# A change to a kernel

A Trainium2 kernel in raw Bass. Each change is traced through the code before it is run; then its result is given, and at the end why.

## The inputs

The reference program's inputs, by name, type and shape:

~~~text
x: float32 [4, 256, 128]
cond_1024: float32 [4, 128]
L0_cond_W_mod: float32 [128, 768]
L0_cond_b_mod: float32 [768]
L0_cond_W_qkv: float32 [128, 3072]
L0_cond_W_out: float32 [1024, 128]
L0_cond_b_out: float32 [128]
L0_cond_W1: float32 [128, 512]
L0_cond_b1: float32 [512]
L0_cond_W2: float32 [512, 128]
L0_cond_b2: float32 [128]
L1_cond_w_norm1: float32 [128]
L1_cond_t1_w1: float32 [128, 128]
L1_cond_t1_b1: float32 [128]
L1_cond_t1_w2: float32 [128, 256]
L1_cond_t1_b2: float32 [256]
L1_cond_w_norm2: float32 [128]
L1_cond_t2_w1: float32 [128, 128]
L1_cond_t2_b1: float32 [128]
L1_cond_t2_w2: float32 [128, 256]
L1_cond_t2_b2: float32 [256]
L1_cond_wq: float32 [128, 128]
L1_cond_bq: float32 [128]
L1_cond_wk: float32 [128, 128]
L1_cond_bk: float32 [128]
L1_cond_wv: float32 [128, 128]
L1_cond_bv: float32 [128]
L1_cond_wo: float32 [128, 128]
L1_cond_bo: float32 [128]
L1_cond_w_gate: float32 [128, 512]
L1_cond_w_up: float32 [128, 512]
L1_cond_w_down: float32 [512, 128]
L2_cond_wi: float32 [128, 128]
L2_cond_ni: float32 [128]
L2_cond_wf: float32 [128, 128]
L2_cond_nf: float32 [128]
L2_cond_wg: float32 [128, 128]
L2_cond_ng: float32 [128]
L2_cond_wo: float32 [128, 128]
L2_cond_no_: float32 [128]
L2_cond_gn: float32 [128]
L2_cond_wm1: float32 [1024, 128]
L2_cond_nm1: float32 [128]
L2_cond_wm2: float32 [128, 512]
L2_cond_nm2: float32 [512]
L2_cond_wa0: float32 [128, 128]
L2_cond_na0: float32 [128]
L2_cond_wa1: float32 [1152, 128]
L2_cond_na1: float32 [128]
L2_cond_wa2: float32 [128, 576]
L2_cond_na2: float32 [576]
L2_cond_wa3: float32 [768, 128]
L2_cond_ba3: float32 [768]
L2_cond_na3: float32 [128]
L2_cond_wr: float32 [768]
L2_cond_wa4: float32 [768, 768]
L2_cond_ba4: float32 [768]
L2_cond_na4: float32 [768]
L3_cond_norm_g: float32 [128]
L3_cond_norm_b: float32 [128]
L3_cond_Wq: float32 [128, 128]
L3_cond_bq: float32 [128]
L3_cond_Wk: float32 [128, 128]
L3_cond_bk: float32 [128]
L3_cond_Wv: float32 [128, 128]
L3_cond_bv: float32 [128]
L3_cond_emb_W: float32 [128, 256]
L3_cond_emb_b: float32 [256]
L3_cond_sn_g: float32 [128]
L3_cond_sn_b: float32 [128]
L3_cond_out_W: float32 [128, 128]
L3_cond_out_b: float32 [128]
~~~

## The kernel

This version passes the check below. Parts that the changes do not touch are left out, as marked.

~~~python
import concourse.bass as bass
import numpy as np
from concourse import mybir
from contextlib import ExitStack
F32 = mybir.dt.float32
BF16 = mybir.dt.bfloat16
F32R = mybir.dt.float32r
ALU = mybir.AluOpType
ACT = mybir.ActivationFunctionType
AX = mybir.AxisListType.X
P = 128
NB, SEQ = 4, 256
QT = SEQ // P
TT_ = NB * QT
TOK = NB * SEQ
H = 16
DH0, DH1 = 64, 8
INNER = H * DH0
FF = 512
# ... lines 20 to 24 left out
    at, n = {}, 0
    for name, size in sizes:
        at[name] = (n, n + size)
        n += size
    return at, n
W0, W0N = columns([("mod", 768), ("qkv", 3 * INNER), ("out", INNER), ("w1", FF), ("w2", FF)])
W1, W1N = columns([("t1w1", P), ("t1w2", 2 * P), ("t2w1", P), ("t2w2", 2 * P), ("qkv", 3 * P), ("wo", P),
# ... lines 32 to 34 left out
W3, W3N = columns([("qkv", 3 * P), ("out", P), ("emb", 2 * P)])
COL, COLN = columns([("c", NB), ("b_mod", 6), ("b1", 4), ("t1b1", 1), ("t1b2", 2), ("t2b1", 1), ("t2b2", 2),
                     ("wn1", 1), ("wn2", 1), ("embb", 2), ("ng", 1), ("nb", 1), ("sng", 1), ("snb", 1), ("bk3", 1)])
ROW, ROWN = columns([("gates", 2 * P), ("b_out", P), ("b2", P), ("bqkv1", 3 * P), ("bo1", P), ("ni", P),
# ... lines 39 to 48 left out
def cond_seq_kernel(nc, x, w0, w1, w2, wa2, w3, col, row, adr, tab, out):
    ctx = ExitStack()
    with ctx:
        sems = {}
        def S(name):
            if name not in sems:
                sems[name] = ctx.enter_context(nc.semaphore(name))
            return sems[name]
        def sb(name, shape, dt=F32):
            return ctx.enter_context(nc.sbuf_tensor(name, shape, dt))
        w0s, w1s, w3s = sb("w0s", [P, W0N]), sb("w1s", [P, W1N]), sb("w3s", [P, W3N])
        w2s = sb("w2s", [P, W2N])
        wa2s = sb("wa2s", [AC, 6 * P])
        cols, rows = sb("cols", [P, COLN]), sb("rows", [P, ROWN])
        adrs = sb("adrs", [NB, ADRN])
        TAB, TABN = columns(TABLES)
        tabs = sb("tabs", [P, TABN])
        ident = tabs[:, slice(*TAB["ident"])]
# ... lines 67 to 69 left out
        def part(t, at, name, a=0, b=None):
            s, e = at[name]
            return t[:, s + a:(e if b is None else s + b)]
        xs = sb("xs", [P, TT_, P])
        xn = sb("xn", [P, TT_, P])
        tab_ = sb("tab_", [P, 2 * TT_, P])
        ta, tb = tab_[:, 0:TT_, :], tab_[:, TT_:2 * TT_, :]
        xT = sb("xT", [P, TOK])
        big = sb("big", [P, 4 * TOK])
# ... lines 79 to 81 left out
        gates = sb("gates", [P, NB, 2, P])
        silu_c = sb("silu_c", [P, NB])
        mod0 = sb("mod0", [P, 6, NB])
        hid1 = sb("hid1", [P, 2, NB])
        ada1 = sb("ada1", [P, 4, NB])
        emb3 = sb("emb3", [P, 2, NB])
# ... lines 88 to 124 left out
        AREA = H * SEQ + 8 * SEQ + QT * INNER + 3 * QT * SEQ + 2 * QT * SEQ + QT * INNER + 8 * SEQ
        area = sb("area", [P, AREA])
        areab = area[:, :].bitcast(BF16)
        qk, turned = views(area[:, LAYER1_END:], (2, 2 * P), (2 * P,))
        mcol, = views(w0s[:, TOK:], (2, QT * P))
        mcol = mcol.rearrange("p s (q c) -> p s q c", q=QT)
        qT, kT, vs, pT = views(area[:, :], (2, 8 * SEQ), (2, 8 * SEQ), (2, QT * INNER), (4, QT * SEQ))
        prob, aT = views(big[:, :], (4, QT * SEQ), (8 * SEQ,))
        more, = views(ta.rearrange("p t d -> p (t d)"), (2, QT * SEQ))
# ... lines 134 to 138 left out
        par, fT, fTm = views(area[:, :], (NB, OUT6), (TOK,), (TT_, P))
        U_AT = NB * OUT6 + TOK + TT_ * P
        u3, = views(area[:, U_AT:], (2, 3 * 4 * P))
        u3 = u3.rearrange("p h (j t d) -> p h j t d", j=3, t=4)
        hidn, = views(area[:, U_AT:], (TT_, FF))
        JUNK_AT = U_AT + TT_ * FF
        junk, qi, qiT, hq, hqT = views(areab[:, 2 * JUNK_AT:], (2, FF), (3, TT_, P), (3, TOK), (QT, FF), (2, 4, P))
        CTX_AT = JUNK_AT + (2 * FF + 2 * 3 * TOK + QT * FF + 2 * 4 * P) // 2
        ctx3, = views(area[:, CTX_AT:], (NB, P))
        NORMS_AT = CTX_AT + NB * P
# ... lines 149 to 154 stand in the diff
        qka = big[:, :].rearrange("p (s i t d) -> p s i t d", s=2, i=2, t=QT)
        junk1, = views(tb[:, 4:8, :].rearrange("p t d -> p (t d)").bitcast(BF16), (2, FF))
        aT1 = [tab_[:, 4 * n:4 * n + 4, :].rearrange("p t d -> p (t d)") for n in range(2)]
        params = adrs[:, 0:OUT6]
        w2q, wa2q = w2s[:, :].bitcast(BF16), wa2s[:, :].bitcast(BF16)
        l2q = w0s[:, :].bitcast(BF16)
# ... lines 161 to 166 stand in the diff
        def two(i):
            return bank[i][:, :].rearrange("p (t d) -> p t d", d=P)
        ADA_NAMES = ["wa0", "wa1", "wa2", "wa3", "wa4"]
        ADA_DEVIATIONS = {"wa0": P, "wa1": P, "wa2": ADA, "wa3": P, "wr": OUT6, "wa4": OUT6}
# ... lines 171 to 175 left out
        NORMS = ["n0a", "n0b", "n1a", "n1b", "n3", "n3y"]
# ... lines 177 to 181 left out
        def half_of(half):
            return range(4 * half, 4 * half + 4)
# ... lines 184 to 187 left out
        PAIRS = NB * H // 2
# ... lines 189 to 226 left out
        NH = NB * H
        ORDER = (0, 2, 4, 6, 1, 3, 5, 7)
        LEAD = 12
        M_LAG, PV_LAG, F_LAG = 10, 18, 34
# ... lines 231 to 305 left out
        G_BANKS = [ring_bank("G", n, 0) for n in range(3)]
# ... lines 307 to 315 left out
        DOWN_BANK = [G_BANKS[1], bank[7]]
# ... lines 317 to 324 left out
        def _(sp):
            sp.dma_start(cols[:, :], col).then_inc(S("col_in"), 16)
            sp.dma_start(xs[:, :, :], x.rearrange("(t p) d -> p t d", p=P)).then_inc(S("x_in"), 16)
            sp.dma_start(part(w0s, W0, "mod"), w0[:, 0:768]).then_inc(S("wmod_in"), 16)
            sp.dma_start(tabs[:, :], tab).then_inc(S("tab_in"), 16)
            sp.dma_start(adrs[:, :], adr).then_inc(S("adr_in"), 16)
            for i in range(3):
                lo, hi = 768 + i * INNER, 768 + (i + 1) * INNER
                sp.dma_start(w0s[:, lo:hi], w0[:, lo:hi]).then_inc(S(("wq0_in", "wk0_in", "wv0_in")[i]), 16)
            sp.dma_start(rows[:, :], row[0, :].partition_broadcast(P)).then_inc(S("row_in"), 16)
            sp.dma_start(w0s[:, 768 + 3 * INNER:W0N], w0[:, 768 + 3 * INNER:W0N]).then_inc(S("w0_in"), 16)
            sp.dma_start(w1s[:, :], w1).then_inc(S("w1_in"), 16)
            sp.dma_start(w3s[:, :], w3).then_inc(S("w3_in"), 16)
            sp.dma_start(w2s[:, :], w2).then_inc(S("w2_in"), 16)
            sp.dma_start(wa2s[:, :], wa2).then_inc(S("w2_in"), 16)
            for half in range(2):
                sp.wait_ge(S("result"), half + 1)
                sp.dma_start(out[half * 512:(half + 1) * 512, :].rearrange("(t p) d -> p t d", p=P),
                             ta[:, half * 4:half * 4 + 4, :]).then_inc(S("out_stored"), 16)
            sp.wait_ge(S("out_stored"), 32)
        @block.gpsimd
        def _(pool):
# ... lines 347 to 377 left out
            pool.wait_ge(S("a0_normed"), NB)
# ... lines 379 to 412 left out
            pool.wait_ge(S("x_ready"), 2)
# ... lines 414 to 432 left out
        def _(act):
            def acti(o, i, f, **kw):
                return nc.scalar.activation(o, i, f, **kw)
            act.wait_ge(S("col_in"), 16)
            acti(silu_c[:, :], part(cols, COL, "c"), ACT.Silu).then_inc(S("silu_c"), 1)
            act.wait_ge(S("adr_in"), 16)
            acti(SRC["wa0"], SRC["wa0"], ACT.Silu).then_inc(S("silu_row"), 1)
            def modulated(tag, half, scale, bias, f=ACT.Identity, src=None):
                act.wait_ge(S("normed_T"), nth(NORMS, tag, half))
                for b in (2 * half, 2 * half + 1):
                    acti(xT[:, b * SEQ:(b + 1) * SEQ], (src or bank[6 + half])[:, (b % 2) * SEQ:(b % 2 + 1) * SEQ],
                         f, scale=scale(b), bias=bias(b)).then_inc(S("xT"), 1)
# ... lines 445 to 452 left out
            act.wait_ge(S("mod0"), 1)
            for half in range(2):
                modulated("n0a", half, lambda b: mod0[:, 1, b:b + 1], lambda b: mod0[:, 0, b:b + 1])
            def take_unit(i):
# ... lines 457 to 462 left out
                elif j >= 8:
                    u = j - 8
                    acti(vs[:, b % 2, u // 2, u % 2 * 512:(u % 2 + 1) * 512], src, ACT.Copy).then_inc(S("a0_qv"), 1)
            def exponents(n):
# ... lines 467 to 469 left out
                for q in range(QT):
                    e = acti(prob[n % SLOTS][:, q, :], bank[n % 4][:, q * SEQ:(q + 1) * SEQ], ACT.Exp,
                             bias=nmax0[:, n % 4, q:q + 1], accum_out=rsum0[:, n % 4, q:q + 1])
                e.then_inc(S("a0_exp"), 1)
            def take_outputs0(p):
                act.wait_ge(S("a0_PV"), p + 1)
                if p == TOTAL_STEP - VALUE_LAG:
                    act.wait_ge(S("wsum_mm"), 1)
                    acti(wclip[:, :], bank[6][:, SEQ:SEQ + len(QUANT)], ACT.Copy).then_inc(S("wsum_out"), 1)
                acti(aT[:, p % 8, :], bank[6][:, 0:SEQ], ACT.Copy).then_inc(S("a0_aT"), 1)
# ... lines 480 to 490 left out
            def signs(u):
# ... lines 492 to 494 left out
                acti((wa2q if name == "wa2" else w2q)[:, 2 * (lo + (0 if name == "wa2" else W2[name][0])):][:, 0:n],
                     rounded_at[u % 2][0:r, 0:n], ACT.Sign, bias=magic[0:r, 1:2]).then_inc(S("wq"), 1)
            def ada_square(name):
                width = ADA_DEVIATIONS[name]
                o = (early4 if name in EARLY else late4)[:, 0:width]
                acti(by_piece(o) if name == "wa2" else o, SRC[name], ACT.Square, accum_out=a4s[:, 2:3]
                     ).then_inc(S("ada_square"), 1)
            def ada(z):
# ... lines 503 to 507 left out
                    ada_square("wa1")
                if z == GATE:
                    act.wait_ge(S("ada_piece"), ada_pieces("wa1") + 2)
                    acti(forget4, gate4, ACT.Exp, scale=-1.0).then_inc(S("ada_exp"), 1)
# ... lines 512 to 517 stand in the diff
                units = step_units(s)
                for i in units[0:1]:
                    take_unit(i)
                if s < PAIRS:
                    exponents(2 * s)
# ... lines 523 to 525 left out
                if s < PAIRS:
                    exponents(2 * s + 1)
                for u in pieces_of(s):
                    signs(u)
                ada(3 * s + 1)
                for i in units[1:]:
                    take_unit(i)
# ... lines 533 to 549 stand in the diff
            modulated("n1a", 0, lambda b: ada1[:, 0, b:b + 1], lambda b: ada1[:, 1, b:b + 1])
            act.wait_ge(S("x_ready"), 2)
            squares("n1a", 1, lambda t: xs[:, t, :], junk1)
            modulated("n1a", 1, lambda b: ada1[:, 0, b:b + 1], lambda b: ada1[:, 1, b:b + 1])
            def high_parts(b):
                for i, x_ in enumerate((ta, tb)):
                    if b >= 2:
                        act.wait_ge(S("a1_part"), 4 * (b - 2) + 2 * (i + 1))
                    acti(hi_of(b, i), x_[:, b * QT:(b + 1) * QT, :].rearrange("p t (h d) -> p (t h) d", d=DH1)
                         .unsqueeze(2).to_broadcast([P, QT * H, 2, DH1]), ACT.Copy).then_inc(S("a1_hi"), 1)
            for b in range(NB + 1):
# ... lines 561 to 563 left out
                if b >= 1:
                    for n in range(4 * (b - 1), 4 * b):
                        act.wait_ge(S("a1_part"), n + 1)
                        acti(part_place(n), bank[6 + n % 2][:, :].rearrange("p (g t) -> p g t", g=2), ACT.Copy
# ... lines 568 to 581 left out
            def take_outputs(half):
                act.wait_ge(S("a1_aTmm"), half + 1)
                acti(aT1[half], (bank[6] if half else ring_bank("T", 0, 0))[:, :], ACT.Copy).then_inc(S("a1_aT"), 1)
            def norm1b(half):
                act.wait_ge(S("x_ready"), 3 + half)
                squares("n1b", half, lambda t: xs[:, t, :], junk1)
            def take_maxima(c):
                act.wait_ge(S("a1_mT"), c + 1)
                if c >= 2:
                    act.wait_ge(S("a1_Z"), 8 * (c - 1))
                acti(mrow[:, c % 2, :], ring_bank("M", c, 0)[:, 0:SEQ], ACT.Copy).then_inc(S("a1_M"), 1)
            def exponents1(n):
# ... lines 594 to 596 left out
                acti(pT1[:, n % 8].rearrange("p k q -> p (k q)"), bank[4 + n % 3][:, :], ACT.Exp
                     ).then_inc(S("a1_exp"), 1)
            def take_values(b):
                act.wait_ge(S("a1_PV"), 4 * b + 4)
                if b >= 2:
# ... lines 602 to 616 stand in the diff
                for k in pieces:
                    act.wait_ge(S("par_mm"), k + 1)
                    acti(par[:, k // 2, k % 2 * 384:(k % 2 + 1) * 384], PAR_BANK[k][:, 0:384], ACT.Copy
                         ).then_inc(S("par"), 1)
            def gate1(u):
                act.wait_ge(S("m1_mm"), 2 * u + 1)
                j, half = u % 4, u // 4
                acti(big[:, j * TOK + half * 512:j * TOK + half * 512 + 512], M1_BANK[2 * u][:, :],
                     ACT.Gelu).then_inc(S("m1_g"), 1)
            act.wait_ge(S("a1_PV"), NH // 4)
# ... lines 627 to 632 left out
            modulated("n1b", 1, lambda b: ada1[:, 2, b:b + 1], lambda b: ada1[:, 3, b:b + 1], src=bank[5])
# ... lines 634 to 658 left out
            def forgets_T(half):
                act.wait_ge(S("h2_fT"), half + 1)
                acti(fT[:, half * 512:half * 512 + 512], bank[half][:, :], ACT.Copy).then_inc(S("h2_fTs"), 1)
# ... lines 662 to 697 left out
            def hidden_turned(t):
                act.wait_ge(S("m2_hqT"), t + 1)
                acti(hqT[:, t % 2, :, :], bankb[t % 2][:, 0:512], ACT.Copy).then_inc(S("m2_hqTs"), 1)
# ... lines 701 to 718 left out
            def values3(half):
                act.wait_ge(S("l3_vmm"), half + 1)
                acti(big[:, half * 512:half * 512 + 512], bank[4 + half][:, :], ACT.Copy).then_inc(S("l3_v"), 1)
            def keys3(half):
                act.wait_ge(S("l3_kmm"), half + 1)
                acti(fT[:, half * 512:half * 512 + 512], bank[half][:, :], ACT.Identity,
                     bias=part(cols, COL, "bk3")).then_inc(S("l3_k"), 1)
# ... lines 726 to 730 left out
            def exp_queries(half):
                act.wait_ge(S("l3_qsub"), half + 1)
                h4 = slice(4 * half, 4 * half + 4)
                acti(ta[:, h4, :], ta[:, h4, :], ACT.Exp).then_inc(S("l3_qexp"), 1)
            def keys_turned(half):
                act.wait_ge(S("l3_kT"), half + 1)
                acti(tb[:, 4 * half:4 * half + 4, :], two(half), ACT.Copy).then_inc(S("l3_kt"), 1)
# ... lines 738 to 747 left out
            for half in range(2):
                act.wait_ge(S("l3_qT"), half + 1)
                acti(xT[:, half * 512:half * 512 + 512], bank[3 + half][:, :], ACT.Copy).then_inc(S("l3_q"), 1)
# ... lines 751 to 753 left out
        def _(pe):
            mm = nc.tensor.matmul
# ... lines 756 to 770 left out
            def normed_T(tag, half, to=None):
                to = (to or bank[6 + half])[:, :].rearrange("p (t d) -> p t d", d=P)
                pe.wait_ge(S("normed"), nth(NORMS, tag, half))
                for t in half_of(half):
                    m = nc.tensor.transpose(to[:, t % 4, :], xn[:, t, :], ident)
                m.then_inc(S("normed_T"), 1)
# ... lines 777 to 779 left out
            def unit(i):
                b, j = i // UNITS, i % UNITS
                if i < 8:
                    pe.wait_ge(S("xT"), (1, 1, 2, 4)[i % 4])
                else:
                    pe.wait_ge(S("xT"), b + 1)
# ... lines 786 to 789 left out
                to, rhs = bank[unit_bank(i)], xT[:, b * SEQ:(b + 1) * SEQ]
# ... lines 791 to 803 left out
            def pair_scores(p):
# ... lines 805 to 807 left out
                if p >= 2:
                    pe.wait_ge(S("a0_exp"), 2 * p - 2)
# ... lines 810 to 858 left out
            def ada_turned(name, s):
                n, r = ADA_SHAPE[name][0:2]
                pe.wait_ge(S("ada_row"), 2 * ADA_NAMES.index(name) + 2)
                pe.wait_ge(S("a0_pT"), min(2 * s - 4, 2 * PAIRS))
                for ch in range(n):
                    m = nc.tensor.transpose(bank[5][0:r, ch * 4:ch * 4 + 4], ada_row(name)[:, ch * r:(ch + 1) * r],
                                            ident[0:NB, 0:NB])
                m.then_inc(S("ada_qT"), 1)
                ada_read[1] = S("ada_qTs"), ADA_NAMES.index(name) + 1
            def ada_into(name, k, to):
# ... lines 869 to 872 left out
                for ch in range(n):
                    m = mm(to[0:NB, 0:hi - lo], a4T[0:r, ch, :], ada_weight(name, ch, lo, hi),
                           start=(ch == 0), stop=(ch == n - 1))
                m.then_inc(S("ada_mm"), 1)
            def ada_product(name, k, s):
                pe.wait_ge(S("a0_pT"), min(2 * s - (4 if ada_bank(k) == 5 else 3), 2 * PAIRS))
                ada_into(name, k, bank[ada_bank(k)])
                ada_read[ada_bank(k) - 4] = S("ada_piece"), ada_pieces(name) + k + 1
            def ada(z):
                for name in EARLY:
                    if z == USE[name] + TURN:
# ... lines 884 to 889 stand in the diff
                units = step_units(s)
                turned_pair = s - TURN_LAG if TURN_LAG <= s < PAIRS + TURN_LAG else None
                if s < PAIRS:
                    pair_scores(s)
                ada(3 * s)
                for i in units[0:1]:
                    unit(i)
                if turned_pair is not None:
                    turn0(2 * turned_pair)
                    turn0(2 * turned_pair + 1)
# ... lines 900 to 946 stand in the diff
                    pe.wait_ge(S("xT"), 2 * NB + t // QT + 1)
                if t == 4:
                    pe.wait_ge(S("x_ready"), 2)
                if t >= 6:
                    pe.wait_ge(S("a1_qkv"), t - 5)
                mm(bank[(t + 2) % 6][:, 0:3 * P], xT[:, t * P:(t + 1) * P], part(w1s, W1, "qkv"), start=True,
                   stop=True).then_inc(S("a1_qkvmm"), 1)
                if t == 3:
                    normed_T("n1a", 1)
            for n in range(4 * NB):
# ... lines 957 to 960 left out
                for g in range(2):
                    for t in range(QT):
                        m = nc.tensor.transpose(bank[6 + n % 2][:, g * SEQ + t * P:g * SEQ + (t + 1) * P],
                                                qka[:, b % 2, i, t, (2 * c + g) * P:(2 * c + g + 1) * P], ident)
# ... lines 965 to 971 left out
            def kept_busy(n, to):
                for _ in range(n):
                    mm(to.rearrange("p (t d) -> p t d", d=P), identb[:, :],
                       identb[:, :].unsqueeze(1).to_broadcast([P, to.shape[1] // P, P]), start=True, stop=True)
            def weave(i):
                for name in LATE:
                    s = i - WEAVE[name]
                    if s == TURN1:
                        n, r = ADA_SHAPE[name][0:2]
                        pe.wait_ge(S("ada_row"), 2 * ADA_NAMES.index(name) + 2)
                        to = ring_enter("AT", ADA_NAMES.index(name), 0)
# ... lines 983 to 989 left out
            def turn_outputs(half):
                pe.wait_ge(S("a1_norm"), 2 * (half + 1))
                to = bank[6] if half else ring_enter("T", 0, 0)
# ... lines 993 to 995 left out
            def outputs(half):
                pe.wait_ge(S("a1_aT"), half + 1)
                to = bank[5] if half else ring_enter("O", 0, 0)
# ... lines 999 to 1005 left out
            def scores1(n):
                to = [ring_enter("S", x, 0) for x in (n, n + 1)]
# ... lines 1008 to 1014 left out
            def turn_maxima(c):
                pe.wait_ge(S("a1_hl"), c + 1)
                to = ring_enter("M", c, 0)
# ... lines 1018 to 1020 left out
            def shifted_scores(n):
# ... lines 1022 to 1025 left out
                for x in (n, n + 1):
                    r, g, at = group_of(x)
                    mm(bank[4 + x % 3][:, :].rearrange("p (k q) -> p k q", k=QT), picks[r, g, :],
                       mrow[r, x // 8 % 2, :].unsqueeze(1).to_broadcast([32, QT, SEQ]), start=True, stop=False)
                for k in range(QT):
                    for x in (n, n + 1):
                        r, g, at = group_of(x)
                        m = mm(bank[4 + x % 3][:, k * SEQ:(k + 1) * SEQ], kaT[r, g, at + k * P:at + (k + 1) * P],
# ... lines 1034 to 1036 left out
            def values1(u, k):
                b, part_ = u // 4, u // 2 % 2
                if k == 0:
                    pe.wait_ge(S("a1_exp"), 4 * u + 4)
                    if u % 4 == 0 and b:
                        pe.wait_ge(S("a1_av"), b)
                for n in range(4 * u, 4 * u + 4):
                    h = head_of(n)
                    j, low = h % 8 // 2, h % 2
                    at = 16 + ((b * QT + k) * H + h) * 32 - 16 * low
                    m = mm(bank[7][32 * j:32 * j + 32, part_ * SEQ:(part_ + 1) * SEQ], vpad[:, at:at + 32],
                           pT1[:, n % 8, k, :], start=(low == 0 and k == 0), stop=(low == 1 and k == QT - 1))
                if k == QT - 1:
                    m.then_inc(S("a1_PV"), 1)
# ... lines 1051 to 1058 stand in the diff
                                                av[:, b % 2, c * SEQ + q * P:c * SEQ + (q + 1) * P], ident)
                m.then_inc(S("a1_fT"), 1)
            def hidden1(u):
                half, j = u // 8, u % 8 // 2
                if u < 3:
# ... lines 1064 to 1066 left out
                pe.wait_ge(S("xT"), 3 * NB + 2 * half + 2)
                mm(M1_BANK[u][:, :], part(w1s, W1, "up" if u % 2 else "gate", j * P, (j + 1) * P),
                   xT[:, half * 512:half * 512 + 512], start=True, stop=True).then_inc(S("m1_mm"), 1)
            pe.wait_ge(S("a1_qkv"), TT_)
            pe.wait_ge(S("picks"), 1)
            for i in range(0, ROUNDS, 2):
                if i < NH:
                    scores1(i)
                if i < LEAD:
                    kept_busy(4, bank[4][:, :])
                elif i < PV_LAG:
                    kept_busy(3, bank[7][:, :])
                if i % 8 == M_LAG % 8 and 0 <= i - M_LAG < NH:
# ... lines 1080 to 1088 left out
                if 0 <= i - PV_LAG < NH:
                    values1((i - PV_LAG) // 4, (i - PV_LAG) // 2 % 2)
                if LEAD <= i < NH + LEAD:
                    shifted_scores(i - LEAD)
                if i == NORM_ROUND:
                    normed_T("n1b", 0, ring_enter("N", 0, 0))
                if i in GATE_ROUNDS:
                    hidden1(GATE_ROUNDS.index(i))
            def par_products(pieces):
                for k in pieces:
                    pe.wait_ge(S(PAR_FREE[k][0]), PAR_FREE[k][1])
                    b, s = k // 2, k % 2
                    mm(PAR_BANK[k][:, 0:384], part(tabs, TAB, "sel", b * P, (b + 1) * P)[0:NB, :],
                       params[:, s * 384:(s + 1) * 384], start=True, stop=True).then_inc(S("par_mm"), 1)
            hidden1(3)
            turn_outputs(1)
            hidden1(4)
            hidden1(5)
            outputs(1)
            hidden1(6)
# ... lines 1109 to 1122 stand in the diff
                if k >= 2:
                    pe.wait_ge(S("whole_Ts"), k - 1)
                for t in half_of(half):
                    m = nc.tensor.transpose(bankb[6 + k % 2][:, (t % 4) * P:(t % 4 + 1) * P],
                                            qi[:, PLACE[name], t, :], identb[:, :])
                m.then_inc(S("whole_T"), 1)
            def whole_product(k, to):
                name, half = WHOLE[k]
                pe.wait_ge(S("whole_Ts"), k + 1)
                for t in half_of(half):
                    m = mm(two(to)[:, t % 4, :], qiT[:, PLACE[name], t * P:(t + 1) * P], part(l2q, L2Q, name),
# ... lines 1134 to 1136 left out
            def half_T(done, src, half, to):
                for t in half_of(half):
                    m = nc.tensor.transpose(two(to)[:, t % 4, :], src(t), ident)
# ... lines 1140 to 1189 left out
            pe.wait_ge(S("x_ready"), 10)
            for half in range(2):
                normed_T("n3", half)
            def queries_values(half):
                pe.wait_ge(S("xT"), 4 * NB + 2 * half + 2)
# ... lines 1195 to 1200 left out
            for half in range(2):
                pe.wait_ge(S("xT"), 4 * NB + 2 * half + 2)
# ... lines 1203 to 1235 left out
            for t in range(TT_):
                pe.wait_ge(S("xT"), 5 * NB + t // QT + 1)
# ... lines 1238 to 1242 left out
        def _(dve):
            V = nc.vector
            chain = [0]
            def link(ins):
                chain[0] = chain[0] + 1
                ins.then_inc(S("dve_step"), 1)
                dve.wait_ge(S("dve_step"), chain[0])
            def tt(o, a, b, op=ALU.mult):
                return V.tensor_tensor(o, a, b, op)
# ... lines 1252 to 1299 left out
            def largest(ready, half, names, norms):
                dve.wait_ge(S("l2_ready"), ready)
# ... lines 1302 to 1324 left out
            def residual(half, src, at, j, ready, n):
                dve.wait_ge(S(ready), n)
# ... lines 1327 to 1330 left out
                h4 = slice(4 * half, 4 * half + 4)
                tt(xs[:, h4, :], xs[:, h4, :], ta[:, h4, :], ALU.add).then_inc(S("x_ready"), 1)
# ... lines 1333 to 1349 left out
            V.tensor_copy(identb[:, :], ident).then_inc(S("identb"), 1)
# ... lines 1351 to 1353 left out
            ts(mod0[:, 1:5:3, :], mod0[:, 1:5:3, :], 1.0, None, ALU.add).then_inc(S("mod0"), 1)
# ... lines 1355 to 1366 left out
                V.tensor_reduce(nmax[:, c % 2, :, h % 8], ring_bank("S", n, 0)[:, :].rearrange("p (q k) -> p q k", q=QT),
                                AX, ALU.max, negate=True).then_inc(S("a1_max"), 1)
            def maxima(c):
# ... lines 1370 to 1379 left out
                tt(column(1), src, column(0), ALU.subtract).then_inc(S("a1_hl"), 1)
            def normalise(b):
# ... lines 1382 to 1386 left out
                tt(att1[:, b * QT:(b + 1) * QT, :].rearrange("p q (h d) -> p q h d", d=DH1), src[:, :, :, 0:DH1],
                   rrec[:, :, :].unsqueeze(3).to_broadcast([P, QT, H, DH1])).then_inc(S("a1_norm"), 1)
# ... lines 1389 to 1403 left out
            def worth0(p):
                dve.wait_ge(S("a0_exp"), 2 * p + 2)
# ... lines 1406 to 1409 left out
            def batch_out(b):
                dve.wait_ge(S("a0_ymm"), b + 1)
                tt(yb[:, :, :], bank[7][:, 0:QT * P].rearrange("p (q d) -> p q d", q=QT),
                   row_bc(part(rows, ROW, "b_out"), QT), ALU.add).then_inc(S("a0_y"), 1)
# ... lines 1414 to 1424 left out
            def batch_normed(b):
# ... lines 1426 to 1429 left out
                m.then_inc(S("a0_normed"), 1)
# ... lines 1431 to 1511 left out
            def ada_gate(z):
# ... lines 1513 to 1521 left out
                if z == BEGIN["wa2"]:
                    after(gates_made[0])
                    dve.wait_ge(S("ada_piece"), ada_pieces("wa2"))
                    tt(gate4, gate4, up4).then_inc(S("ada_src"), 1)
# ... lines 1526 to 1543 left out
            for s in range(PAIRS + VALUE_LAG + 1):
# ... lines 1545 to 1554 left out
                if s < PAIRS:
# ... lines 1556 to 1565 left out
                    take_keys(i)
                if s % 8 == VALUE_LAG and s > 8:
                    batch_out(s // 8 - 1)
                if s % 8 == VALUE_LAG + 1 and s > 8:
                    batch_normed(s // 8 - 1)
# ... lines 1571 to 1598 stand in the diff
            V.tensor_copy(picks[:, :, :], part(tabs, TAB, "pick").unsqueeze(2).to_broadcast([P, 4, P])
                          ).then_inc(S("picks"), 1)
            def roped(t, lo=0, hi=DH1):
                return tab_.rearrange("p (i t) (h d) -> p t i h d", i=2, d=DH1)[:, t, :, :, lo:hi]
            def table(t, name, lo, hi):
                return part(tabs, TAB, name, t % QT * 2 * DH1, (t % QT + 1) * 2 * DH1)\
                    .rearrange("p (i d) -> p i d", i=2)[:, :, lo:hi].unsqueeze(2).to_broadcast([P, 2, H, hi - lo])
            def heads(v, lo, hi):
                return v.rearrange("p (i h d) -> p i h d", i=2, d=DH1)[:, :, :, lo:hi]
            def low_parts(b):
                for i, x_ in enumerate((ta, tb)):
                    dve.wait_ge(S("a1_hi"), 2 * b + i + 1)
                    tt(lo_of(b, i), x_[:, b * QT:(b + 1) * QT, :].rearrange("p t (h d) -> p (t h) d", d=DH1)
                       .unsqueeze(2).to_broadcast([P, QT * H, 2, DH1]), hi_of(b, i, F32), ALU.subtract
                       ).then_inc(S("a1_lo"), 1)
            for t in range(TT_):
                dve.wait_ge(S("a1_qkvmm"), t + 1)
                tt(vtm[:, t, :, 0:DH1], bank[(t + 2) % 6][:, 2 * P:3 * P].rearrange("p (h d) -> p h d", d=DH1),
                   part(rows, ROW, "bqkv1", 2 * P, 3 * P).rearrange("p (h d) -> p h d", d=DH1), ALU.add)
                tt(qk[:, t % 2, :], bank[(t + 2) % 6][:, 0:2 * P], part(rows, ROW, "bqkv1", 0, 2 * P),
# ... lines 1619 to 1625 left out
                tt(roped(t), roped(t), heads(turned, 0, 8), ALU.add).then_inc(S("a1_rope"), 1)
# ... lines 1627 to 1656 left out
            def attention_out(half):
                dve.wait_ge(S("a1_ymm"), half + 1)
                h4 = slice(4 * half, 4 * half + 4)
                src = (bank[5] if half else ring_bank("O", 0, 0))[:, :].rearrange("p (t d) -> p t d", d=P)
                link(tt(xn[:, h4, :], src, row_bc(part(rows, ROW, "bo1"), 4), ALU.add))
                tt(xs[:, h4, :], xs[:, h4, :], xn[:, h4, :], ALU.add).then_inc(S("x_ready"), 1)
            for i in range(ROUNDS):
# ... lines 1664 to 1671 left out
                if i == F_LAG + 2 * H + 2:
                    dve.wait_ge(S("x_ready"), 3)
                    rms_norm("n1b", 0)
                if i == SCALE_ROUND:
                    dve.wait_ge(S("normed_T"), nth(NORMS, "n1b", 0))
                    dve.wait_ge(S("a1_fT"), NB - 1)
                    for b in range(2):
                        ts(xT[:, b * SEQ:(b + 1) * SEQ], ring_bank("N", 0, 0)[:, b * SEQ:(b + 1) * SEQ],
                           ada1[:, 2, b:b + 1], ada1[:, 3, b:b + 1], ALU.mult, ALU.add).then_inc(S("xT"), 1)
                weave(i)
            def gated_hidden(u):
# ... lines 1683 to 1686 left out
                tt(o, o, M1_BANK[2 * u + 1][:, :]).then_inc(S("m1_u"), 1)
            def mlp_out1(half):
                dve.wait_ge(S("m1_ymm"), half + 1)
                h4 = slice(4 * half, 4 * half + 4)
                tt(xs[:, h4, :], xs[:, h4, :], DOWN_BANK[half][:, :].rearrange("p (t d) -> p t d", d=P), ALU.add).then_inc(S("x_ready"), 1)
                dve.wait_ge(S("x_ready"), 5 + half)
# ... lines 1693 to 1696 left out
            dve.wait_ge(S("x_ready"), 4)
# ... lines 1698 to 1724 left out
            def gated(half):
                dve.wait_ge(S("h2_act"), 5 + half)
                h4 = slice(4 * half, 4 * half + 4)
                return mark(tt(fTm[:, h4, :], fTm[:, h4, :], row_bc(part(rows, ROW, "gn"), 4)))
            for half in range(2):
                dve.wait_ge(S("h2_act"), 3 + half)
                h4 = slice(4 * half, 4 * half + 4)
# ... lines 1732 to 1758 left out
            for half in range(2):
                residual(half, two(half), 0, 2, "h2_mm", 7 + half)
                dve.wait_ge(S("x_ready"), 7 + half)
# ... lines 1762 to 1804 left out
            for half in range(2):
                residual(half, two(6 + half), 1, 5, "m2_ymm", 4 * half + 4)
                dve.wait_ge(S("x_ready"), 9 + half)
# ... lines 1808 to 1822 left out
            def queries_top(half):
# ... lines 1824 to 1827 left out
                tt(qh[:, hs, :], qh[:, hs, :], by_head(qmx[:, hs]), ALU.subtract).then_inc(S("l3_qsub"), 1)
# ... lines 1829 to 1833 left out
            for half in range(2):
# ... lines 1835 to 1838 left out
                tt(qh[:, hs, :], qh[:, hs, :], by_head(qmx[:, hs])).then_inc(S("l3_qsoft"), 1)
# ... lines 1840 to 1853 left out
            for half in range(2):
                h4, b2 = slice(4 * half, 4 * half + 4), slice(2 * half, 2 * half + 2)
# ... lines 1856 to 1858 left out
            for half in range(2):
                dve.wait_ge(S("l3_omm"), half + 1)
                h4 = slice(4 * half, 4 * half + 4)
                tt(ta[:, h4, :], two(half), xs[:, h4, :], ALU.add).then_inc(S("result"), 1)
def shape_tables():
    at, n = columns(TABLES)
# ... lines 1865 to 1886 left out
def kernel(**inputs):
# ... lines 1888 to 1894 left out
    w1 = np.concatenate([L(1, "t1_w1"), L(1, "t1_w2"), L(1, "t2_w1"), L(1, "t2_w2"), L(1, "wq"), L(1, "wk"),
                         L(1, "wv"), L(1, "wo"), L(1, "w_gate"), L(1, "w_up"), chunks(L(1, "w_down"))], 1)
    w2 = np.concatenate([L(2, "wa0").T, L(2, "wa1").T, L(2, "wa3").T, chunks(L(2, "wa4").T), L(2, "wi").T,
# ... lines 1898 to 1902 left out
    cols = np.concatenate([c.T, col(L(0, "b_mod")), col(L(0, "b1")), col(L(1, "t1_b1")), col(L(1, "t1_b2")),
# ... lines 1904 to 1907 left out
    rows = np.concatenate([bm[2 * P:3 * P], bm[5 * P:], L(0, "b_out"), L(0, "b2"), L(1, "bq"), L(1, "bk"),
# ... lines 1909 to 1922 left out
~~~

## The check

Each version is built for the chip and then run in the instruction-level simulator with its race detector on. The run must end, and the outputs must be finite and agree with the reference within bounds. A version can fail by a data race, a semaphore race, a deadlock, NaN or inf, wrong values, a read of memory that it has not written, or a refusal by the build. The simulator fills memory that was never written with NaN and refuses most reads of bytes that still belong to an earlier tile.

## Change 1, to the kernel above

~~~diff
--- before.py
+++ after.py
@@ -149,6 +149,11 @@
         dev2, sq, top2, am2, qs = views(area[:, NORMS_AT:], (11, TT_), (11, TT_), (2, 12), (2, 12), (2, 12))
         top2, am2, qs = (v.rearrange("p h (j t) -> p h j t", j=3) for v in (top2, am2, qs))
         yb = tb[:, 6:6 + QT, :]
+        def hidden1_at(j, half, a=0, b=4 * P):
+            return big[:, j * TOK + half * 512 + a:j * TOK + half * 512 + b]
+        def hidden0(j, half, a=0, b=4 * P):
+            return area[:, j * 512 + a:j * 512 + b] if half == 0 else big[:, j * TOK + 512 + a:j * TOK + 512 + b]
+        NORM0_STEP, HIDDEN0_STEP = NB * H // 2, NB * H // 2 + 1
         att1 = xn
         pT1 = big[:, :].rearrange("p (s k q) -> p s k q", s=8, k=QT)
         av = xT[:, :].rearrange("p (s n) -> p s n", s=2)
@@ -161,6 +166,8 @@
         rounded_at = [tb[:, 3 * n:3 * n + 3, :].rearrange("p t d -> p (t d)") for n in range(2)]
         bank = [ctx.enter_context(nc.psum_tensor(f"bank{i}", [P, 512], F32)) for i in range(8)]
         bankb = [b[:, :].bitcast(BF16) for b in bank]
+        M0_BANK = [bank[1], bank[2], bank[3], bank[0], bank[4], bank[5], bank[6], bank[7]]
+        DOWN0_BANK = [bank[1], bank[0]]
         block = ctx.enter_context(nc.Block())
         def row_bc(r, n):
             return r.unsqueeze(1).to_broadcast([r.shape[0], n, r.shape[1]])
@@ -512,6 +519,10 @@
                 if z == BEGIN["wa2"]:
                     act.wait_ge(S("ada_src"), 1)
                     ada_square("wa2")
+            def gelu0(u):
+                act.wait_ge(S("m0_hmm"), u + 1)
+                acti(hidden0(u % 4, u // 4), M0_BANK[u][:, :], ACT.Gelu, bias=part(cols, COL, "b1", u % 4, u % 4 + 1)
+                     ).then_inc(S("m0_h"), 1)
             for u in range(4):
                 take_unit(u)
             for s in range(PAIRS + VALUE_LAG):
@@ -533,17 +544,20 @@
                 if s >= VALUE_LAG:
                     take_outputs0(s - VALUE_LAG)
                 ada(3 * s + 2)
+                if s == NORM0_STEP:
+                    modulated("n0b", 0, lambda b: mod0[:, 4, b:b + 1], lambda b: mod0[:, 3, b:b + 1], src=bank[0])
+                if s == HIDDEN0_STEP:
+                    gelu0(0)
+                    gelu0(1)
+            gelu0(2)
+            gelu0(3)
             act.wait_ge(S("t_mm"), 1)
             for i in range(2):
-                acti(hid1[:, i, :], bank[3][:, 4 * i:4 * i + 4], ACT.Silu,
+                acti(hid1[:, i, :], bank[2][:, 4 * i:4 * i + 4], ACT.Silu,
                      bias=part(cols, COL, ("t1b1", "t2b1")[i])).then_inc(S("hid1"), 1)
-            for half in range(2):
-                modulated("n0b", half, lambda b: mod0[:, 4, b:b + 1], lambda b: mod0[:, 3, b:b + 1])
-            for u in range(8):
-                act.wait_ge(S("m0_hmm"), u + 1)
-                j, half = u % 4, u // 4
-                acti(big[:, j * TOK + half * 512:j * TOK + half * 512 + 512], bank[u][:, :], ACT.Gelu,
-                     bias=part(cols, COL, "b1", j, j + 1)).then_inc(S("m0_h"), 1)
+            modulated("n0b", 1, lambda b: mod0[:, 4, b:b + 1], lambda b: mod0[:, 3, b:b + 1])
+            for u in range(4, 8):
+                gelu0(u)
             act.wait_ge(S("x_ready"), 1)
             squares("n1a", 0, lambda t: xs[:, t, :], junk1)
             act.wait_ge(S("ada_cols"), 1)
@@ -602,15 +616,15 @@
                     act.wait_ge(S("a1_fT"), b - 1)
                 acti(av[:, b % 2, :], bank[7][:, :], ACT.Copy).then_inc(S("a1_av"), 1)
             for i in range(ROUNDS):
-                if i % 8 == (M_LAG + 1) % 8 and 0 <= i - M_LAG - 1 < NH:
-                    take_maxima((i - M_LAG - 1) // 8)
+                if i % H == (F_LAG - 2) % H and 0 <= i - F_LAG + 2 < NH:
+                    take_values((i - F_LAG + 2) // H)
+                if i % 8 == M_LAG % 8 and 0 <= i - M_LAG < NH:
+                    take_maxima((i - M_LAG) // 8)
                 if i == TURN_OUT + 1:
                     take_outputs(0)
                 weave(i)
                 if LEAD <= i < NH + LEAD:
                     exponents1(i - LEAD)
-                if i % H == (F_LAG - 1) % H and 0 <= i - F_LAG + 1 < NH:
-                    take_values((i - F_LAG + 1) // H)
                 if i == F_LAG + 2 * H:
                     norm1b(0)
             def take_par(pieces):
@@ -884,6 +898,20 @@
                         ada_turned(name, z // 3)
                 for name, k in ada_products(z):
                     ada_product(name, k, z // 3)
+            def hidden0_in(u):
+                j, half = u % 4, u // 4
+                pe.wait_ge(S("xT"), NB + (4 if half else 2))
+                if half == 0:
+                    pe.wait_ge(S("a0_exp"), 2 * PAIRS - (2, 1, 0, 0)[u])
+                mm(M0_BANK[u][:, :], part(w0s, W0, "w1", j * P, (j + 1) * P), xT[:, half * 512:half * 512 + 512],
+                   start=True, stop=True).then_inc(S("m0_hmm"), 1)
+            def down_half(tag, w, at, name, half, to, ready, src):
+                pe.wait_ge(S(ready[0]), ready[1])
+                for t in half_of(half):
+                    for j in range(4):
+                        m = mm(to[:, (t % 4) * P:(t % 4 + 1) * P], src(j, half, (t % 4) * P, (t % 4 + 1) * P),
+                               part(w, at, name, j * P, (j + 1) * P), start=(j == 0), stop=(j == 3))
+                m.then_inc(S(tag), 1)
             for i in range(8):
                 unit(i)
             for s in range(PAIRS + VALUE_LAG + 1):
@@ -900,47 +928,45 @@
                 for i in units[1:]:
                     unit(i)
                 ada(3 * s + 2)
+                if s == NORM0_STEP:
+                    pe.wait_ge(S("a0_normed"), 2)
+                    pe.wait_ge(S("a0_exp"), 2 * PAIRS - 3)
+                    for t in range(4):
+                        m = nc.tensor.transpose(two(0)[:, t, :], xn[:, t, :], ident)
+                    m.then_inc(S("normed_T"), 1)
+                if s == HIDDEN0_STEP:
+                    hidden0_in(0)
+                    hidden0_in(1)
+                if s == HIDDEN0_STEP + 1:
+                    hidden0_in(2)
+                    hidden0_in(3)
                 if s % 8 == VALUE_LAG and s > 8:
                     result(s // 8 - 1)
                 if VALUE_LAG <= s < PAIRS + VALUE_LAG:
                     pair_values(s - VALUE_LAG)
             pe.wait_ge(S("w1_in"), 16)
+            pe.wait_ge(S("m0_h"), 2)
             for i in range(2):
-                m = mm(bank[3][:, 4 * i:4 * i + 4], part(w1s, W1, ("t1w1", "t2w1")[i]), part(cols, COL, "c"),
+                m = mm(bank[2][:, 4 * i:4 * i + 4], part(w1s, W1, ("t1w1", "t2w1")[i]), part(cols, COL, "c"),
                        start=True, stop=True)
             m.then_inc(S("t_mm"), 1)
+            down_half("m0_ymm", w0s, W0, "w2", 0, DOWN0_BANK[0], ("m0_h", 4), hidden0)
             pe.wait_ge(S("hid1"), 2)
             for i in range(2):
                 for half in range(2):
-                    m = mm(bank[4][:, 8 * i + 4 * half:8 * i + 4 * half + 4],
+                    m = mm(bank[2][:, 16 + 8 * i + 4 * half:16 + 8 * i + 4 * half + 4],
                            part(w1s, W1, ("t1w2", "t2w2")[i], half * P, (half + 1) * P), hid1[:, i, :],
                            start=True, stop=True)
             pe.wait_ge(S("w3_in"), 16)
             for half in range(2):
-                m = mm(bank[4][:, 16 + 4 * half:20 + 4 * half], part(w3s, W3, "emb", half * P, (half + 1) * P),
+                m = mm(bank[2][:, 32 + 4 * half:36 + 4 * half], part(w3s, W3, "emb", half * P, (half + 1) * P),
                        silu_c[:, :], start=True, stop=True)
             m.then_inc(S("cond_mm"), 1)
             pe.wait_ge(S("a0_y"), NB)
-            normed_T("n0b", 0)
             normed_T("n0b", 1)
-            def down_half(tag, w, at, name, half, to, ready):
-                pe.wait_ge(S(ready[0]), ready[1])
-                for t in half_of(half):
-                    for j in range(4):
-                        m = mm(to[:, (t % 4) * P:(t % 4 + 1) * P], big[:, j * TOK + t * P:j * TOK + (t + 1) * P],
-                               part(w, at, name, j * P, (j + 1) * P), start=(j == 0), stop=(j == 3))
-                m.then_inc(S(tag), 1)
-            for u in range(8):
-                j, half = u % 4, u // 4
-                pe.wait_ge(S("xT"), NB + (4 if u >= 4 else 2))
-                if u == 4:
-                    pe.wait_ge(S("ada_cols"), 1)
-                m = mm(bank[u][:, :], part(w0s, W0, "w1", j * P, (j + 1) * P), xT[:, half * 512:half * 512 + 512],
-                       start=True, stop=True)
-                m.then_inc(S("m0_hmm"), 1)
-                if u == 5:
-                    down_half("m0_ymm", w0s, W0, "w2", 0, bank[0], ("m0_h", 4))
-            down_half("m0_ymm", w0s, W0, "w2", 1, bank[1], ("m0_h", 8))
+            for u in range(4, 8):
+                hidden0_in(u)
+            down_half("m0_ymm", w0s, W0, "w2", 1, DOWN0_BANK[1], ("m0_h", 8), hidden0)
             normed_T("n1a", 0)
             for t in range(TT_):
                 if t % QT == 0:
@@ -1051,8 +1077,7 @@
             def turn_values(b):
                 to = ring_enter("F", b, 0)
                 if b < NB - 1:
-                    kept_busy(6, to[:, :])
-                pe.wait_ge(S("a1_av"), b + 1)
+                    pe.wait_ge(S("a1_av"), b + 1)
                 for q in range(QT):
                     for c in range(2):
                         m = nc.tensor.transpose(to[:, (2 * q + c) * P:(2 * q + c + 1) * P],
@@ -1109,14 +1134,14 @@
             hidden1(7)
             pe.wait_ge(S("par_rows"), 1)
             par_products(range(2))
-            down_half("m1_ymm", w1s, W1, "down", 0, DOWN_BANK[0], ("m1_u", 4))
+            down_half("m1_ymm", w1s, W1, "down", 0, DOWN_BANK[0], ("m1_u", 4), hidden1_at)
             pe.wait_ge(S("x_ready"), 4)
             normed_T("n1b", 1, bank[5])
             par_products(range(2, 4))
             for u in range(8, 16):
                 hidden1(u)
             par_products(range(4, 8))
-            down_half("m1_ymm", w1s, W1, "down", 1, DOWN_BANK[1], ("m1_u", 8))
+            down_half("m1_ymm", w1s, W1, "down", 1, DOWN_BANK[1], ("m1_u", 8), hidden1_at)
             def turn_whole(k):
                 name, half = WHOLE[k]
                 pe.wait_ge(S("whole"), k + 1)
@@ -1571,28 +1596,29 @@
             batch_normed(NB - 1)
             dve.wait_ge(S("a0_normed"), NB)
             dve.sem_inc(S("normed"), 2)
+            def mlp_out(half):
+                dve.wait_ge(S("m0_ymm"), half + 1)
+                h4 = slice(4 * half, 4 * half + 4)
+                src = DOWN0_BANK[half][:, :].rearrange("p (t d) -> p t d", d=P)
+                link(tt(ta[:, h4, :], src, row_bc(part(rows, ROW, "b2"), 4), ALU.add))
+                for b in (2 * half, 2 * half + 1):
+                    m = tt(ta[:, 2 * b:2 * b + 2, :], ta[:, 2 * b:2 * b + 2, :], row_bc(gates[:, b, 1, :], QT))
+                link(m)
+                tt(xs[:, h4, :], xs[:, h4, :], ta[:, h4, :], ALU.add).then_inc(S("x_ready"), 1)
+            mlp_out(0)
             dve.wait_ge(S("cond_mm"), 1)
-            link(tt(ada1[:, 0:2, :], bank[4][:, 0:8].rearrange("p (j b) -> p j b", b=NB),
+            link(tt(ada1[:, 0:2, :], bank[2][:, 16:24].rearrange("p (j b) -> p j b", b=NB),
                     part(cols, COL, "t1b2").unsqueeze(2).to_broadcast([P, 2, NB]), ALU.add))
-            link(tt(ada1[:, 2:4, :], bank[4][:, 8:16].rearrange("p (j b) -> p j b", b=NB),
+            link(tt(ada1[:, 2:4, :], bank[2][:, 24:32].rearrange("p (j b) -> p j b", b=NB),
                     part(cols, COL, "t2b2").unsqueeze(2).to_broadcast([P, 2, NB]), ALU.add))
             for i, w in ((0, "wn1"), (2, "wn2")):
                 link(ts(ada1[:, i, :], ada1[:, i, :], 1.0, part(cols, COL, w), ALU.add, ALU.mult))
-            link(tt(emb3[:, :, :], bank[4][:, 16:24].rearrange("p (j b) -> p j b", b=NB),
+            link(tt(emb3[:, :, :], bank[2][:, 32:40].rearrange("p (j b) -> p j b", b=NB),
                     part(cols, COL, "embb").unsqueeze(2).to_broadcast([P, 2, NB]), ALU.add))
             link(ts(emb3[:, 0, :], emb3[:, 0, :], 1.0, None, ALU.add))
             link(V.scalar_tensor_tensor(emb3[:, 1, :], emb3[:, 0, :], part(cols, COL, "snb"), emb3[:, 1, :],
                                         ALU.mult, ALU.add))
             ts(emb3[:, 0, :], emb3[:, 0, :], part(cols, COL, "sng"), None, ALU.mult).then_inc(S("ada_cols"), 1)
-            def mlp_out(half):
-                dve.wait_ge(S("m0_ymm"), half + 1)
-                h4 = slice(4 * half, 4 * half + 4)
-                link(tt(ta[:, h4, :], two(half), row_bc(part(rows, ROW, "b2"), 4), ALU.add))
-                for b in (2 * half, 2 * half + 1):
-                    m = tt(ta[:, 2 * b:2 * b + 2, :], ta[:, 2 * b:2 * b + 2, :], row_bc(gates[:, b, 1, :], QT))
-                link(m)
-                tt(xs[:, h4, :], xs[:, h4, :], ta[:, h4, :], ALU.add).then_inc(S("x_ready"), 1)
-            mlp_out(0)
             rms_norm("n1a", 0)
             mlp_out(1)
             dve.wait_ge(S("v_zero"), 2)
~~~

### Trace

1. The diff, in order:
   - Helpers: `hidden1_at`, `hidden0` (half 0 in `area[:, 0:2048]`, half 1 in `big`), `NORM0_STEP` = 32 and `HIDDEN0_STEP` = 33.
   - `M0_BANK` = banks 1,2,3,0,4,5,6,7; `DOWN0_BANK` = banks 1,0.
   - ACT: `gelu0`; the first half of n0b and four gelus start at the end of attention 0; `t_mm` is read from bank 2.
   - ACT rounds: `take_values` moves from lag 33 to lag 32, ahead of the exponents; `take_maxima` moves from lag 11 to lag 10.
   - PE: `hidden0_in`, and `down_half` with a source function; transposes into bank 0 at s=32; conditioning products in bank 2.
   - PE `turn_values`: `kept_busy` goes, and the `a1_av` wait moves under the `if`.
   - PE `m1_ymm` calls pass `hidden1_at`.
   - DVE: `mlp_out(0)` precedes the conditioning; reads move to bank 2 and `DOWN0_BANK`.

2. Does the transpose into bank 0 at s=32 overwrite scores still being read? Exponent n reads `bank[n % 4]`, so bank 0 is last used by n=60, and its increment brings `a0_exp` to 61. The line is `pe.wait_ge(S("a0_exp"), 2 * PAIRS - 3)` = 61. It also waits `a0_normed` 2 for `xn` tiles 0 to 3. Closed.

3. Are the four first hidden banks free? u=0 is bank 1, n=61, wait 62. u=1 is bank 2, n=62, wait 63. u=2 is bank 3, n=63, wait 64. u=3 is bank 0, which n0b half 0 reads on ACT; `S("xT")` at NB+2 comes after both of those activations. All exact.

4. Does `hidden0` half 0 overwrite live data? `area[:, 0:2048]` lies in `qT`, which is 2*8*256 = 4096 columns. Its last readers are the scores of pair 31. Gelu 0 waits for `m0_hmm`, issued on PE after them; the Trainium skill's TensorE page has matmuls start and complete in program order, so those reads are over. Half 1 lands at `big[:, j*1024+512 ...]`, over `prob` and `aT`. It follows `xT` NB+4, itself behind `normed_T("n0b", 1)` and `a0_y` NB, hence after the last result products. Both halves hold.

5. Bank 2 for conditioning: u=1 was read by gelu0(1), and the PE waits `m0_h` 2 before writing columns 0 to 7. The second products use columns 16 to 31 and the third 32 to 39, and DVE reads 16:24, 24:32, 32:40. `hid1` reads columns 0 to 7 in the same bank, but PE waits `hid1` 2 before the next writes. Bank 1 for the down product waits `m0_h` 4, and bank 0 was read by gelu 3, also below 4. `hidden0_in(4..7)` uses banks 4 to 7 after n0b half 1 has read bank 7 (`xT` NB+4). For n1a, t=0 uses bank 2, after DVE's `ada_cols`, on which the ACT modulation depends.

6. Can the early MLP deadlock? ACT at s=32 takes outputs, then waits for the transposes; PE at s=32 issues the transposes, then the pair values. ACT's output there waits on PE's values, which stand behind `a0_normed` 2. DVE's batch 1 comes at s = 16+VALUE_LAG+1, whose output needs only earlier pairs. At s=33 PE waits `xT` NB+2, which ACT issues at the end of s=32. After the loop ACT runs gelus 2 and 3, then waits `t_mm`; PE issues hidden 2 and 3 at s=34, then waits `m0_h` 2. `VALUE_LAG` is not shown, but the order has no cycle provided the loops reach those steps.

7. Do the ACT round moves close a cycle? `take_values(0)` at i=32 needs `a1_PV` 4. values1(3, 1) comes at PE round 18+12+2 = 32, and needs `a1_exp` 16, issued by ACT in rounds 12 to 27. For b=1, ACT round 48 against PE round 48, `a1_exp` 32 issued by round 43. For b=3, round 80, `a1_PV` 16, and exponents ended at round 75. No cycle among these. The maxima at round 10+8c wait `a1_mT` from the same PE round; only left-out lines sit between.

8. `turn_values` now reads:
   `if b < NB - 1:` then `pe.wait_ge(S("a1_av"), b + 1)`, followed by the transposes of `av[:, b % 2, ...]`.
   For b=0, 1, 2 the waits are 1, 2, 3, as before. For b=3, `3 < 3` is false and nothing waits for 4. Previously the wait stood outside the `if`, so b=3 waited too.

9. Does another line order PE behind ACT's `acti(av[:, b % 2, :], bank[7][:, :], ACT.Copy)` for b=3? That copy is issued on ACT in round 80 after `a1_PV` 16. The last `values1` wait on the same semaphore is `pe.wait_ge(S("a1_av"), b)` with b=3, satisfied by copy 2. The exponents, which PE waits on, end with n=63 in ACT round 75, before the copy. `ring_enter("F", 3, 0)` is partly unseen; its name and its other uses concern a PSUM ring bank being free. A wait on earlier users of that bank cannot cover a copy from bank 7 into `av`, unless the user came after it. ACT's work following round 80 is `weave` (whose schedule is hidden) and then the post-loop gates. `hidden1(3)` on PE follows the loop as well. No printed line supplies the order.

10. What does the read meet? `av` slot 1 was written for b=1, so its bytes are not unwritten: PE reads `av[:, 1, :]` while ACT writes it, with no edge. PE's own FIFO orders the transposes only after values1, and the copy starts only after that same `a1_PV`. The write and read are therefore concurrent on different engines. If the read wins, batch 3 receives batch 1's values, but the detector sees the pair first.

11. The rest: `down_half` with `hidden1_at` addresses `j*TOK + half*512 + (t%4)*P`, equal to the old `j*TOK + t*P` (t=5: 512+128 = 640). `hidden0` at half 0 gives `j*512 + t*P`, matching gelu's layout. `mlp_out(0)` earlier on DVE needs `m0_ymm` 1, which PE issues before the `hid1` wait, so DVE's later `cond_mm` wait is met.

12. The early MLP traces clean, with each bank's wait matching its last reader. The missing `a1_av` 4 is met on every schedule of the printed code: two engines, the same SBUF bytes, no order. The forecast is a data race in the last batch's value turn; a hidden wait in `ring_enter` is the only way out.

Verdict before the run: it fails with a data race (chance of passing: 6 in 100).

### Result

The version failed with a data race.

~~~text
RaceCondition: Single-core race (core 0)
WRITE(xT) without proper synchronization with prior op READ(xT) which is PE instruction #1378, but this WRITE is only synchronized with PE instructions through #1377.
Prior Instruction I-3586 :  PE Matmult wait:S[a1_norm]>=3 out=[dt.float32@bank2_set:[[512, 128], [1, 128]]] in=[dt.float32@tabs_set+64:[[847, 128], [1, 128]], dt.float32@xT_set+512:[[1024, 128], [1, 128]]] start_tensor_calc=True stop_tensor_calc=True is_transpose=True tile_size=(128, 128) tile_position=(0, 0) 
Current Instruction I-1165 : ACT Activation wait:S[a1_fT]>=2 out=[dt.float32@xT_set+512:[[1024, 128], [1, 512]]] in=[dt.float32@bank7_set:[[512, 128], [1, 512]], 0, 1, 0] func=ActivationFunctionType.Copy  update:S[a1_av]++1
~~~

## Trying a fix

Steps 8 to 10 found it: the PE transpose reads `av` slot 1, `xT_set+512`, while the ACT copy that writes it, waiting for `a1_fT` 2, is the one for b=3. The PE read's own `a1_norm` wait of 3 does not order that copy. The `a1_av` wait must cover every batch.

~~~diff
--- before.py
+++ after.py
@@ -1077,6 +1077,5 @@
             def turn_values(b):
                 to = ring_enter("F", b, 0)
-                if b < NB - 1:
-                    pe.wait_ge(S("a1_av"), b + 1)
+                pe.wait_ge(S("a1_av"), b + 1)
                 for q in range(QT):
                     for c in range(2):
~~~

For b=3 the transposes again wait for `a1_av` 4, so they follow the ACT copy they read. That copy needs `a1_PV` 16 from PE round 80 and `a1_fT` 2, both issued earlier on PE, so the printed order has no cycle. `kept_busy` stays removed from `turn_values`. A hidden wait in the moved ACT rounds, or a second fault after this point that the race concealed, is the remaining risk and looks small. Chance of passing: 92 in 100.

The patched version passed the check.

The run confirms that the unconditional wait is enough for the check; it was not run on a chip. The patch cures the fault and gives up only the new condition on the wait: `kept_busy` stays removed, and the early MLP and the round moves remain. The forecast's claim that `a1_fT` 2 is issued earlier on PE rests on the call of `turn_values`, which is left out.

## Why change 1 failed

The deciding rule lies in the code's semaphores: PE's read of a slot of `av` must be ordered after the ACT copy that fills it, by a wait on that copy or by a chain of other waits. The message names the read as the prior operation and the copy as the write that is not ordered with it, so nothing held the transpose back until the copy for b=3. Before the change the wait stood outside the `if` and gave that order for every b. On a chip the result is at risk too: the Trainium skill's architecture page says engines run in parallel and unsynced access to the same memory is a real hazard.

The trace in hindsight. The trace's forecast was right, by the right cause. Step 8 decided it: "For b=3, `3 < 3` is false and nothing waits for 4". Steps 9 and 10 hold as well.

Step 9 left `ring_enter("F", 3, 0)` open, since its body is left out; the reported race settles that no hidden wait there supplied the order. Step 6 rested on the unprinted `VALUE_LAG`, and step 7 on left-out lines. The patched version passed with only this wait restored, so the early MLP and the round moves hold in the simulator; that settles nothing for a chip.

To carry over. When a wait is moved under an existing conditional, trace by hand each trip that the condition skips, and check whether any other chain of waits gives the order that the moved wait gave there. A condition meant for filler work, such as the last batch's skipped `kept_busy`, need not hold for the wait.
